# A change to a kernel

A Trainium2 kernel in raw Bass. Each change is traced through the code before it is run; then its result is given, and at the end why.

## The inputs

From the reference program:

~~~python
kernel_name = 'mk_prb_d1_jaxref_r8_406f87'
_drawn_inputs = setup_inputs
def setup_inputs(seed: int=0):
    np.random.seed(seed)
    _w = jnp.asarray
    def _L0_attn_setup():
        import jax, jax.numpy as jnp
        import numpy as np
        D_MODEL = 128
        H = 16
        BZ = 64
        key = jax.random.key(seed)
        ks = jax.random.split(key, 9)
        B, N = (4, 512)
        s = 1.0 / np.sqrt(D_MODEL)
        x = jax.random.normal(ks[0], (B, N, D_MODEL), jnp.float32)
        Wq = jax.random.normal(ks[1], (D_MODEL, D_MODEL), jnp.float32) * s
        Wk = jax.random.normal(ks[2], (D_MODEL, D_MODEL), jnp.float32) * s
        Wv = jax.random.normal(ks[3], (D_MODEL, D_MODEL), jnp.float32) * s
        Wo = jax.random.normal(ks[4], (D_MODEL, D_MODEL), jnp.float32) * s
        bq = jax.random.normal(ks[5], (D_MODEL,), jnp.float32) * 0.01
        bk = jax.random.normal(ks[6], (D_MODEL,), jnp.float32) * 0.01
        bv = jax.random.normal(ks[7], (D_MODEL,), jnp.float32) * 0.01
        bo = jax.random.normal(ks[8], (D_MODEL,), jnp.float32) * 0.01
        return {'x': x, 'Wq': Wq, 'bq': bq, 'Wk': Wk, 'bk': bk, 'Wv': Wv, 'bv': bv, 'Wo': Wo, 'bo': bo}
    _L0_attn_in = _L0_attn_setup()
    def _L0_ffn_setup():
        import jax, jax.numpy as jnp
        import numpy as np
        BS, L, D = (4, 256, 128)
        H, E, K = (8, 16, 2)
        HD = D // H
        I = 512 // H
        key = jax.random.key(seed)
        ks = jax.random.split(key, 10)
        s = lambda k, shp, fan: jax.random.normal(k, shp, jnp.float32) / np.sqrt(fan)
        return {'x': jax.random.normal(ks[0], (BS, L, D), jnp.float32), 'Wm': s(ks[1], (D, D), D), 'bm': jnp.zeros((D,), jnp.float32), 'expert_emb': jax.random.normal(ks[2], (HD, E), jnp.float32), 'W1': s(ks[3], (E, HD, I), HD), 'b1': jnp.zeros((E, I), jnp.float32), 'W2': s(ks[4], (E, I, HD), I), 'b2': jnp.zeros((E, HD), jnp.float32), 'Wo': s(ks[5], (D, D), D), 'bo': jnp.zeros((D,), jnp.float32)}
    _L0_ffn_in = _L0_ffn_setup()
    _d = {'L0_attn_x': _L0_attn_in['x'], 'L0_attn_Wq': _L0_attn_in['Wq'], 'L0_attn_bq': _L0_attn_in['bq'], 'L0_attn_Wk': _L0_attn_in['Wk'], 'L0_attn_bk': _L0_attn_in['bk'], 'L0_attn_Wv': _L0_attn_in['Wv'], 'L0_attn_bv': _L0_attn_in['bv'], 'L0_attn_Wo': _L0_attn_in['Wo'], 'L0_attn_bo': _L0_attn_in['bo'], 'L0_ffn_Wm': _L0_ffn_in['Wm'], 'L0_ffn_bm': _L0_ffn_in['bm'], 'L0_ffn_expert_emb': _L0_ffn_in['expert_emb'], 'L0_ffn_W1': _L0_ffn_in['W1'], 'L0_ffn_b1': _L0_ffn_in['b1'], 'L0_ffn_W2': _L0_ffn_in['W2'], 'L0_ffn_b2': _L0_ffn_in['b2'], 'L0_ffn_Wo': _L0_ffn_in['Wo'], 'L0_ffn_bo': _L0_ffn_in['bo']}
    _x0 = _d['L0_attn_x']
    _d['L0_attn_x'] = jax.random.normal(jax.random.fold_in(jax.random.key(seed), 1), (16, 512, 128), dtype=_x0.dtype)
    del _x0
    return _d
def setup_inputs(seed=0):
    import zlib
    import numpy as np
    out = dict(_drawn_inputs(seed))
    spreads = {'L0_ffn_bm': (0.0, 0.1),
     'L0_ffn_b1': (0.0, 0.1),
     'L0_ffn_b2': (0.0, 0.1),
     'L0_ffn_bo': (0.0, 0.1)}
    factors = {'L0_attn_bq': 38.231, 'L0_attn_bk': 64.0, 'L0_attn_bv': 5.843, 'L0_attn_bo': 6.164}
    for name, (base, spread) in spreads.items():
        noise = np.random.default_rng([zlib.crc32(name.encode()), seed]).standard_normal(out[name].shape)
        drawn = base * np.exp(spread * noise) if base else spread * noise
        out[name] = jnp.asarray(drawn.astype(out[name].dtype))
    for name, factor in factors.items():
        out[name] = (out[name] * factor).astype(out[name].dtype)
    return out
~~~

## The kernel

This version passes the check below. Parts that the changes do not touch are left out, as marked.

~~~python
from contextlib import ExitStack
import concourse.bass as bass
from concourse import mybir
F32 = mybir.dt.float32
BF16 = mybir.dt.bfloat16
U32 = mybir.dt.uint32
ALU = mybir.AluOpType
ACT = mybir.ActivationFunctionType
AX = mybir.AxisListType
B, N, D = 16, 512, 128
P = 128
NT = N // P
AH, AD = 16, 8
NG = AH // 2
BZ = 64
NBK = N // BZ
FH, FD = 8, 16
NE, HID = 16, 64
NTILE = NE * HID // P
EPS = 1e-5
SCALE = float(AD) ** -0.5
TERMS = [(0, 0), (0, 1), (0, 2), (1, 0), (1, 1), (2, 0)]
HEAD_DMAS = 2 * len(TERMS)
MXR = NG * NBK // 2
QK_ROWS = len(TERMS) * AD
HALF = 64
# ... lines 27 to 30 left out
GROUPS = FH * NTILE // 2
G_RING = 8
UNITS = [[(0, 0), (1, 128), (7, 320), (2, 512), (3, 768)], [(4, 0), (5, 256), (6, 512)]]
UNIT_WIDTH = [1024, 768]
# ... lines 35 to 40 left out
def key_range(i):
    if i == 0:
        return 0, N
# ... lines 44 to 58 stand in the diff
BEFORE_OUT_C = sum(k % 2 for gi in range(OUT_AT) for part in chunks_at(gi) for k in part)
class Count:
    def __init__(self):
        self.base, self.n = 0, 0
    def up(self, k=1):
        self.n += k
        return self.base + self.n
    @property
    def now(self):
        return self.base + self.n
def over_batches(eng, counts, prologue, body):
    prologue()
    before = [c.n for c in counts]
# ... lines 72 to 79 left out
    body(B - 2, True, False)
    body(B - 1, False, False)
def wait(eng, sem, value):
# ... lines 83 to 89 stand in the diff
        def ps(name, shape):
# ... lines 91 to 98 stand in the diff
        bo_sb = sb("bo", [P, D])
        emb_sb = sb("emb", [P, P])
        arena = sb("arena", [P, 2 * G_RING * 2 * N])
# ... lines 102 to 110 left out
        w1_st = sb("w1_st", [FFN_ROWS + 3, NE * HID], BF16)
        w2_sb = sb("w2", [P, NTILE, 32])
        b2_sb = sb("b2", [P, P])
# ... lines 114 to 120 stand in the diff
        idle = sb("idle", [P, 1])
        zero_col = sb("zero_col", [P, 1])
        stats = sb("stats", [P, NT, 6])
        mean_var = sb("mean_var", [P, NT, 2])
        var_eps = sb("var_eps", [P, NT])
        rstd = sb("rstd", [P, NT])
# ... lines 127 to 154 stand in the diff
        const_in = sem("const_in")
        made = sem("made")
        w1_split = sem("w1_split")
        w1_in = sem("w1_in")
        x_in, xr_in = sem("x_in"), sem("xr_in")
# ... lines 160 to 166 stand in the diff
        ring_full, ring_free = sem("ring_full"), sem("ring_free")
        u_full, u_free = sem("u_full"), sem("u_free")
# ... lines 169 to 176 stand in the diff
        x_rows = x.rearrange("(b t p) d -> b p t d", p=P, t=NT)
        out_rows = out.rearrange("(b t p) d -> b p t d", p=P, t=NT)
        loads = [
            (wm_sb[:, :], wm), (ident[:, :], ident_d), (wq_sb[:, :], wq), (wk_sb[:, :], wk),
            (bias3[:, 0:1], bq), (bias3[:, 1:2], bk), (bias3[:, 2:3], bm), (emb_sb[:, :], emb),
# ... lines 182 to 192 stand in the diff
            x_used, xr_used, c_seen, ring_seen = Count(), Count(), Count(), Count()
            q_s, k_s, t_s, g_s, m_s = Count(), Count(), Count(), Count(), Count()
            counts = [x_used, xr_used, c_seen, ring_seen, q_s, k_s, t_s, g_s, m_s]
            def load_x(b):
                wait(sp, xn_ready, x_used.now)
                x_used.up()
                sp.dma_start(xt[:, :, :], x_rows[b]).then_inc(x_in, 16)
            def restack_t():
# ... lines 201 to 207 stand in the diff
                        r = HALF * ab + AD * s
                        sp.dma_start(k_st[r:r + AD, ab, :, :],
                                     k_parts[HALF * ab:HALF * (ab + 1), part, :]).then_inc(k_in, 16)
            def restack_g():
                sp.wait_ge(g_split, g_s.up())
                for ab in range(2):
                    for part in range(3):
                        r = HALF * ab + NE * part
                        sp.dma_start(g_st[r:r + NE, :, :],
# ... lines 217 to 228 stand in the diff
                        r = HALF * ab + AD * s
                        sp.dma_start(k_dg[r:r + AD, :, N * ab:N * (ab + 1)],
                                     k_turned[HALF * ab:HALF * (ab + 1), part, :]).then_inc(kd_in, 16)
            def place_max():
                for h in range(2):
                    sp.wait_ge(m_split, m_s.up())
                    for ab in range(2):
                        for part in range(3):
                            r = HALF * ab + QK_ROWS + part
                            sp.dma_start(q_st[r:r + 1, 4 * h:4 * h + 4, :],
                                         m_parts[:, h, part, HALF * ab:HALF * (ab + 1)]).then_inc(m_in, 16)
                ring_seen.up(GROUPS + 2 * NG)
            def store(b, before):
                sp.wait_ge(c_free, c_seen.up(OUT_C + before))
                sp.dma_start(out_rows[b], y[:, :, :]).then_inc(y_out, 16)
            def prologue():
                load_x(0)
                for dst, src in loads:
                    sp.dma_start(dst, src).then_inc(const_in, 16)
                sp.wait_ge(made, N_MADE)
                for ab in range(2):
                    r = HALF * ab + QK_ROWS
                    sp.dma_start(k_dg[r:r + 3, :, N * ab:N * (ab + 1)], minus_d).then_inc(w1_in, 16)
                sp.wait_ge(w1_split, 1)
                for s, (_, part) in enumerate(TERMS):
                    sp.dma_start(w1_st[FD * s:FD * (s + 1), :], w1parts[0:FD, part, :]).then_inc(w1_in, 16)
                for part in range(3):
                    r = FFN_ROWS + part
# ... lines 257 to 263 stand in the diff
                c_seen.up(3 + CHUNK_C + 3)
            def body(b, more, more2):
                if more2:
                    load_x(b + 2)
                wait(sp, xb_ready, xr_used.now)
                xr_used.up()
# ... lines 270 to 276 stand in the diff
                store(b, BEFORE_OUT_C if more else 0)
                if more:
                    place_max()
                    c_seen.up(CHUNK_C - BEFORE_OUT_C + (3 if more2 else 0))
            over_batches(sp, counts, prologue, body)
            sp.wait_ge(y_out, 16 * B)
# ... lines 283 to 290 stand in the diff
            def power():
                pool.wait_ge(var_ready, var_s.up())
                nc.gpsimd.tensor_tensor(rstd[:, :], var_eps[:, :], minus_half[:, :], ALU.pow).then_inc(rstd_ready, 1)
            zeros = zero_col[:, :].broadcast_to([P, N])
            def split(src, parts, done):
                link(nc.gpsimd.tensor_tensor(parts[:, 0, :], src, zeros, ALU.add))
                link(nc.gpsimd.tensor_tensor(qk_tmp[:, :], src, parts[:, 0, :], ALU.subtract))
                link(nc.gpsimd.tensor_tensor(parts[:, 1, :], qk_tmp[:, :], zeros, ALU.add))
                nc.gpsimd.tensor_tensor(parts[:, 2, :], qk_tmp[:, :], parts[:, 1, :], ALU.subtract).then_inc(done, 1)
# ... lines 300 to 305 stand in the diff
                wait(pool, k_in, k_in_s.now)
                k_in_s.up(HEAD_DMAS * 16)
                pool.wait_ge(c_free, c_s.up())
                split(k32[:, :], k_parts, k_split)
                pool.wait_ge(k_split, k_s.up())
                wait(pool, kd_in, kd_in_s.now)
                kd_in_s.up(HEAD_DMAS * 16)
                for part in range(3):
                    ins = nc.gpsimd.tensor_tensor(
# ... lines 315 to 318 left out
            def gelu_phase(early):
                for j in range(FH):
                    pool.wait_ge(u_free, u_s.up(2))
                    nc.gpsimd.tensor_tensor(gated[:, 2 * j, :], gated[:, 2 * j, :], gated[:, 2 * j + 1, :],
                                            ALU.add).then_inc(halves_added, 1)
                    if early and j == 1:
                        power()
                c_s.up(CHUNK_C + (1 if early else 0))
            def prologue():
# ... lines 328 to 333 stand in the diff
                pool.wait_ge(made, N_MADE)
                nc.gpsimd.tensor_tensor(bo_sb[:, :], bo_two[:, 0, :], bo_two[:, 1, :], ALU.add).then_inc(made, 1)
                pool.wait_ge(made, N_MADE + 1)
                power()
                c_s.up()
                split_qk()
# ... lines 340 to 348 stand in the diff
                    c_s.up(SUM_C + OUT_C)
                    u_s.up()
                    gelu_phase(more2)
            over_batches(pool, counts, prologue, body)
        @block.scalar
        def _(act):
            ring_s, l2_s, g_s, s_s, c_s, o1_s = (Count() for _ in range(6))
            counts = [ring_s, l2_s, g_s, s_s, c_s, o1_s]
            def take_xnT():
                act.wait_ge(s_full, s_s.up())
                nc.scalar.activation(xnT[:, :], s_bank[:, :], ACT.Identity).then_inc(s_free, 1)
            def gate_exp():
                act.wait_ge(s_free, s_s.up())
                nc.scalar.activation(pz[:, :], z[:, :], ACT.Exp).then_inc(pz_ready, 1)
            def take_q():
                act.wait_ge(c_full, c_s.up())
                nc.scalar.activation(q32[:, :], c_bank[:, :], ACT.Identity, bias=bq_scaled[:, :],
                                     scale=SCALE).then_inc(c_free, 1)
            def take_k():
                act.wait_ge(c_full, c_s.up())
                nc.scalar.activation(k32[:, :], c_bank[:, :], ACT.Identity, bias=bias3[:, 1:2]).then_inc(c_free, 1)
            def copy_gates(n):
                act.wait_ge(g_full, g_s.up())
                if n >= 2:
                    act.wait_ge(u_free, l2_s.now + n - 1)
                nc.scalar.activation(gates[:, n % 2, :], g_bank[:, :], ACT.Identity).then_inc(g_free, 1)
# ... lines 375 to 381 stand in the diff
                            act.wait_ge(u_full, l2_s.now + (gi - G_RING) // 2 + 1)
                        nc.scalar.activation(hid[:, gi % G_RING, :, :], ring[:, gi % 2, :, :],
# ... lines 384 to 391 stand in the diff
                    if early and gi == K_AT:
                        take_k()
                l2_s.up(2 * FH)
# ... lines 395 to 406 left out
            def body(b, more, more2):
                for g in range(NG):
                    for n in range(2):
                        act.wait_ge(ring_full, ring_s.up())
                        at = n * UNIT_WIDTH[0]
                        src = ring[:, n, :, :].rearrange("p a n -> p (a n)")[:, 0:UNIT_WIDTH[n]]
# ... lines 413 to 425 left out
        def _(dve):
            step = Count()
            x_s, r_s, sf, cf, uf, gf, pz_s = (Count() for _ in range(7))
            m_s, t_s, g_s, t_in_s, g_in_s, m_in_s, xb_s, y_s, comb_s, v_s, o_s = (Count() for _ in range(11))
            counts = [step, x_s, r_s, sf, cf, uf, gf, pz_s, m_s, t_s, g_s, t_in_s, g_in_s, m_in_s, xb_s, y_s,
                      comb_s, v_s, o_s]
            def link(ins):
                ins.then_inc(dve_done, 1)
                dve.wait_ge(dve_done, step.up())
# ... lines 435 to 475 left out
            def route():
# ... lines 477 to 492 left out
                nc.vector.tensor_tensor(by_expert(c1), by_expert(z2), per_head(5), ALU.mult).then_inc(gate_ready, 1)
            def take_gates():
                dve.wait_ge(s_full, sf.up())
                nc.vector.tensor_copy(gT32[:, :], s_bank[:, :]).then_inc(s_free, 1)
                dve.wait_ge(s_free, sf.now)
                wait(dve, g_in, g_in_s.now)
                g_in_s.up(16 * 6)
                split(gT32[:, :], g_parts, dve_tmp[:, :], g_split)
# ... lines 501 to 512 stand in the diff
                dve.wait_ge(full, cnt.up())
                for i, col, n, width in REDUCES[c]:
                    at = g % 4 * NBK + i
# ... lines 516 to 518 left out
                ins.then_inc(free, 1)
            def take_mT(h):
                rows = slice(0, MXR)
                dve.wait_ge(s_full, sf.up())
                nc.vector.tensor_copy(mT32[:, :], s_bank[rows, 0:P]).then_inc(s_free, 1)
                dve.wait_ge(s_free, sf.now)
                wait(dve, m_in, m_in_s.now)
                m_in_s.up(16 * 6)
                split(mT32[:, :], m_parts[:, h, :, :], m_tmp[:, :], m_split)
                dve.wait_ge(m_split, m_s.up())
            def gate_half(n):
                dve.wait_ge(g_free, gf.up())
                dve.wait_ge(u_full, uf.up())
                nc.vector.tensor_tensor(gated[:, n, :], u_bank[:, :], gates[:, n % 2, :], ALU.mult).then_inc(u_free, 1)
            def take_comb():
                dve.wait_ge(c_full, cf.up())
                nc.vector.tensor_copy(combT[:, :], c_bank[:, :]).then_inc(c_free, 1)
            def take_o(grp):
                bank, full, free = ((u_bank, u_full, u_free), (g_bank, g_full, g_free))[grp]
                dve.wait_ge(full, uf.up() if grp == 0 else gf.now)
                nc.vector.tensor_copy(o_sb[:, grp, :], bank[:, :]).then_inc(free, 1)
# ... lines 540 to 566 stand in the diff
                        norm_stats()
                    if early and gi == NORM_AT:
                        normalise()
                    if early and gi == TURN_AT:
                        sf.up()
# ... lines 572 to 580 stand in the diff
                        take_mT(MAX_AT.index(gi))
                    if early and gi == T_AT:
                        take_t()
                if early:
                    take_logits()
            def prologue():
                nc.vector.memset(t_st[:, :, :], 1.0).then_inc(made, 1)
                nc.vector.memset(g_st[:, :, :].bitcast(U32), 0).then_inc(made, 1)
                nc.vector.memset(v_dg[:, :, :, :], 0.0).then_inc(made, 1)
                nc.vector.memset(mx[0][:, :], 0.0)
                nc.vector.memset(mx[1][:, :], 0.0)
                dve.wait_ge(made, N_MADE)
                for ab in range(2):
                    rows = slice(HALF * ab, HALF * (ab + 1))
# ... lines 595 to 608 left out
            def body(b, more, more2):
                if more:
                    split_t()
# ... lines 612 to 637 stand in the diff
            def turn_xn():
                pe.wait_ge(xn_ready, xn_s.up())
                claim(s_free, s_uses)
# ... lines 641 to 644 left out
            def project_t():
                pe.wait_ge(s_free, xnT_at[0])
                project(wm_sb, c_bank, c_free, c_uses, c_full)
                t_at[0] = c_uses.now
            def project(weight, bank, free, uses, full):
                claim(free, uses)
                mm(bank[:, :], weight[:, :], xnT[:, :], start=True, stop=True).then_inc(full, 1)
            def logits():
                pe.wait_ge(c_free, t_at[0])
# ... lines 654 to 657 left out
            def turn_gates():
                pe.wait_ge(gate_ready, gate_s.up())
                claim(s_free, s_uses)
                for j in range(NT):
                    ins = nc.tensor.transpose(s_bank[:, j * P:(j + 1) * P], c1[:, j * P:(j + 1) * P], ident[:, :])
                ins.then_inc(s_full, 1)
            def values():
                claim(s_free, s_uses)
                for m in range(NBK):
                    for ab in range(2):
                        ins = mm(s_bank[HALF * ab:HALF * (ab + 1), m * HALF:(m + 1) * HALF],
                                 xnT[:, m * BZ:(m + 1) * BZ], wv_sb[:, HALF * ab:HALF * (ab + 1)], start=True, stop=True)
                ins.then_inc(s_full, 1)
            def score_chunk(g, c):
                bank, full, free, uses = ((s_bank, s_full, s_free, s_uses), (c_bank, c_full, c_free, c_uses))[c % 2]
                claim(free, uses)
                for i, col in CHUNKS[c]:
# ... lines 675 to 681 stand in the diff
                claim(s_free, s_uses)
                nc.tensor.transpose(s_bank[:, 0:P], mx[h][:, :], ident[:, :]).then_inc(s_full, 1)
            def hidden(gi):
                h = HEAD_ORDER[gi // 4]
                for a in range(2):
# ... lines 687 to 701 stand in the diff
            def combine():
                pe.wait_ge(halves_added, added_s.up(FH))
                claim(c_free, c_uses)
# ... lines 705 to 709 left out
                ins.then_inc(c_full, 1)
            def shifted(g, n):
                for m, col in UNITS[n]:
                    for lo, width in query_runs(m):
                        bank, c0 = col // N, col % N
# ... lines 715 to 718 left out
            def attend(grp, ms):
                if 0 in ms:
                    claim((u_free, g_free)[grp], (u_uses, g_uses)[grp])
                bank = (u_bank, g_bank)[grp]
                for m in ms:
                    for lo, width in query_runs(m):
                        n = next(k for k in range(2) if m in [a for a, _ in UNITS[k]])
                        col = dict(UNITS[n])[m] + n * UNIT_WIDTH[0]
                        off = 0 if lo == 0 else BZ
                        for q in range(4):
                            ins = mm(bank[32 * q:32 * (q + 1), lo:lo + width], v_dg[:, m, 4 * grp + q, :],
                                     prob_half[grp][:, q, col + off:col + off + width],
# ... lines 731 to 753 stand in the diff
                        if gi < 2:
                            if with_out:
                                pe.wait_ge(prob_ready, prob_s.now + gi - 1)
                        else:
# ... lines 758 to 786 stand in the diff
                        turn_max(MAX_AT.index(gi))
                    if early and gi == T_AT:
                        project_t()
# ... lines 790 to 796 left out
            def prologue():
                pe.wait_ge(const_in, 16 * len(loads))
                pe.wait_ge(made, N_MADE)
# ... lines 800 to 802 left out
                project(wq_sb, c_bank, c_free, c_uses, c_full)
                project(wk_sb, c_bank, c_free, c_uses, c_full)
                turn_gates()
# ... lines 806 to 811 stand in the diff
                        pe.wait_ge(m_in, m_s.up(16 * 6))
                    for n in range(2):
                        if g == 0:
                            pe.wait_ge(hid_ready, hid_s.now + n - 1)
                        else:
                            pe.wait_ge(prob_ready, prob_s.now + 2 * g + n - 1)
                        shifted(g, n)
                    if g == 1:
                        combine()
                    if g >= 4:
# ... lines 822 to 836 stand in the diff
    import ml_dtypes as _ml
    import numpy as _np
    import concourse.bacc as _bacc
# ... lines 840 to 842 left out
    f32 = _np.float32
    def pair_cols(w):
# ... lines 845 to 852 stand in the diff
    b2 = _np.zeros((2, NE, FH // 2, FH // 2, 2, FD), f32)
    for hp in range(FH // 2):
        for ab in range(2):
# ... lines 856 to 863 left out
    for ab in range(2):
        for part in range(3):
            for e in range(NE):
                gate_spread[ab, NE * part + e, ab, e // 8, e % 8, :] = 1
    head_sum = _np.zeros((NE // 2, FD, 2, 2, FD), f32)
# ... lines 869 to 886 stand in the diff
    nc = _bacc.Bacc("TRN2", target_bir_lowering=False, num_devices=1)
    feed, args = {}, []
# ... lines 889 to 896 left out
~~~

## The check

Each version is built for the chip and then run in the instruction-level simulator with its race detector on. The run must end, and the outputs must be finite and agree with the reference within bounds. A version can fail by a data race, a semaphore race, a deadlock, NaN or inf, wrong values, a read of memory that it has not written, or a refusal by the build. The simulator fills memory that was never written with NaN and refuses most reads of bytes that still belong to an earlier tile.

## Change 1, to the kernel above

~~~diff
--- before.py
+++ after.py
@@ -44,15 +44,16 @@
     return BZ * (i - 1), BZ * min(i + 2, NBK)
 CHUNKS = [[(0, 0)], [(1, 0), (2, 192), (7, 384)], [(3, 0), (4, 192)], [(5, 0), (6, 192)]]
 REDUCES = [[(0, 0, 1, 512)], [(1, 0, 2, 192), (7, 384, 1, 128)], [(3, 0, 2, 192)], [(5, 0, 2, 192)]]
-FIRST_CHUNK = 6
-MAX_AT = (19, GROUPS - 1)
-LAG = 5
-OUT_AT = 8
+FIRST_CHUNK = 5
+MAX_AT = (18, GROUPS - 2)
+SECOND_AT = [5 + 28 * n // 15 for n in range(2 * FH)]
+TURN_O_AT, TURN_BACK_AT, OUT_AT = 5, 7, 9
 STATS_AT, NORM_AT = 12, 17
-TURN_AT = GROUPS - 2
-T_AT, Q_AT, K_AT = GROUPS, GROUPS + 2, GROUPS + 3
+TURN_AT = GROUPS - 3
+T_AT, Q_AT, K_AT = GROUPS - 1, GROUPS, GROUPS + 1
+STEPS = GROUPS + 2
 OUT_S, CHUNK_S, GATES_S = 1, 2 * NG + 2, 1
-OUT_C, CHUNK_C, SUM_C = 2, 2 * NG, 1
+OUT_C, CHUNK_C, SUM_C = 3, 2 * NG, 1
 def chunks_at(gi):
     here = [k for k in range(4 * NG) if FIRST_CHUNK + 3 * k // 4 == gi]
     return here[:1], here[1:]
@@ -83,7 +84,7 @@
     if not (isinstance(value, int) and value <= 0):
         eng.wait_ge(sem, value)
 def program(nc, x, wq, bq, wk, bk, wv, bv, wo_a, wm, bm, emb, w1b1, w2, b2, wo_f, bo_a, bo_f,
-            ident_d, gate_spread_d, head_sum_d, den_spread_d, rank_d, minus_d, out):
+            ident_d, gate_spread_d, head_sum_d, rank_d, minus_d, out):
     with ExitStack() as ctx:
         def sb(name, shape, dt=F32):
             return ctx.enter_context(nc.sbuf_tensor(name, shape, dt))
@@ -91,8 +92,7 @@
             return ctx.enter_context(nc.psum_tensor(name, shape, F32))
         def sem(name):
             return ctx.enter_context(nc.semaphore(name))
-        wq_sb, wk_sb, wv_sb, wm_sb, wof_sb = (sb(n, [P, D]) for n in ("wq", "wk", "wv", "wm", "wof"))
-        woa_sb = sb("woa", [P, 2, D])
+        wq_sb, wk_sb, wv_sb, wm_sb, woa_sb, wof_sb = (sb(n, [P, D]) for n in ("wq", "wk", "wv", "wm", "woa", "wof"))
         bias3 = sb("bias3", [P, 3])
         bq_scaled = sb("bq_scaled", [P, 1])
         bv_sb = sb("bv", [P, D])
@@ -114,7 +114,6 @@
         ident = sb("ident", [P, P])
         gate_spread = sb("gate_spread", [P, 4, P], BF16)
         head_sum = sb("head_sum", [P, 2, 32])
-        den_spread = sb("den_spread", [P, P])
         rank = sb("rank", [P, NT * FH * NE])
         minus_half = sb("minus_half", [P, NT])
         xt = sb("xt", [P, NT, D])
@@ -127,28 +126,32 @@
         xn = sb("xn", [P, NT, D])
         xnT = sb("xnT", [P, N])
         q32, k32, t32, gT32 = (sb(n, [P, N]) for n in ("q32", "k32", "t32", "gT32"))
-        qk_tmp, dve_tmp = sb("qk_tmp", [P, N]), sb("dve_tmp", [P, N])
+        qk_tmp = sb("qk_tmp", [P, N])
         q_parts, k_parts, t_parts, g_parts = (sb(n, [P, 3, N], BF16) for n in
                                               ("q_parts", "k_parts", "t_parts", "g_parts"))
         k_turned = sb("k_turned", [P, 3, N], BF16)
         rt = [P, NT * FH * NE]
-        z, pz, c1, one1, z2, one2 = (sb(n, rt) for n in ("z", "pz", "c1", "one1", "z2", "one2"))
+        z, pz, c1, z2 = (sb(n, rt) for n in ("z", "pz", "c1", "z2"))
+        gates = sb("gates", [P, 2, N])
+        one1, one2 = gates[:, 0, :], gates[:, 1, :]
+        dve_tmp = z2
         top = sb("top", [P, 8, NT * FH])
         t_st = sb("t_st", [FFN_ROWS + 3, FH, N], BF16)
         g_st = sb("g_st", [P, FH // 2, N], BF16)
         q_st = sb("q_st", [P, NG, N], BF16)
+        q_ch = sb("q_ch", [P, NG, N], BF16)
         k_st = sb("k_st", [P, 2, NG, N], BF16)
         k_dg = sb("k_dg", [P, NG, 2 * N], BF16)
         v_dg = sb("v_dg", [P, NBK, NG, 32])
-        gates = sb("gates", [P, 2, N])
         mx = [sb(f"mx{h}", [P, P]) for h in range(2)]
         mT32, m_tmp = sb("mT32", [MXR, P]), sb("m_tmp", [MXR, P])
         m_parts = sb("m_parts", [MXR, 2, 3, P], BF16)
         combT = sb("combT", [P, N])
         o_sb = sb("o_sb", [P, 2, N])
-        rden = sb("rden", [P, 2, N])
+        rden = sb("rden", [P, 2, NT * 8])
+        o_tok = sb("o_tok", [P, NT, D])
+        oT = sb("oT", [P, N])
         xr = sb("xr", [P, NT, D])
-        xb = sb("xb", [P, NT, D])
         y = sb("y", [P, NT, D])
         ring = ps("ring", [P, 2, 2, N])
         u_bank, g_bank, s_bank, c_bank = (ps(n, [P, N]) for n in ("u_bank", "g_bank", "s_bank", "c_bank"))
@@ -160,7 +163,7 @@
         var_ready, rstd_ready, xn_ready = sem("var_ready"), sem("rstd_ready"), sem("xn_ready")
         q_split, k_split = sem("q_split"), sem("k_split")
         t_split, g_split, m_split = sem("t_split"), sem("g_split"), sem("m_split")
-        t_in, g_in, q_in, k_in, m_in = (sem(n) for n in ("t_in", "g_in", "q_in", "k_in", "m_in"))
+        t_in, g_in, q_in, qc_in, k_in, m_in = (sem(n) for n in ("t_in", "g_in", "q_in", "qc_in", "k_in", "m_in"))
         pz_ready = sem("pz_ready")
         gate_ready = sem("gate_ready")
         v_ready = sem("v_ready")
@@ -169,8 +172,7 @@
         g_full, g_free = sem("g_full"), sem("g_free")
         s_full, s_free = sem("s_full"), sem("s_free")
         c_full, c_free = sem("c_full"), sem("c_free")
-        hid_ready, gated_ready, prob_ready = sem("hid_ready"), sem("gated_ready"), sem("prob_ready")
-        comb_ready, o_ready, on_ready = sem("comb_ready"), sem("o_ready"), sem("on_ready")
+        hid_ready, prob_ready = sem("hid_ready"), sem("prob_ready")
         k_turn, kd_in, halves_added = sem("k_turn"), sem("kd_in"), sem("halves_added")
         xb_ready, y_out = sem("xb_ready"), sem("y_out")
         dve_done, act_done, pool_done = sem("dve_done"), sem("act_done"), sem("pool_done")
@@ -182,11 +184,11 @@
             (w1raw[:, :], w1b1), (rank[:, :], rank_d.broadcast_to([P, NT * FH * NE])),
             (wv_sb[:, :], wv), (bv_sb[:, :], bv.broadcast_to([P, D])),
             (w2_sb[:, :, :], w2), (b2_sb[:, :], b2), (gate_spread[:, :, :], gate_spread_d),
-            (head_sum[:, :, :], head_sum_d), (den_spread[:, :], den_spread_d),
-            (wof_sb[:, :], wo_f), (woa_sb[:, :, :], wo_a),
+            (head_sum[:, :, :], head_sum_d),
+            (wof_sb[:, :], wo_f), (woa_sb[:, :], wo_a),
             (bo_two[:, 0, :], bo_a.broadcast_to([P, D])), (bo_two[:, 1, :], bo_f.broadcast_to([P, D])),
         ]
-        N_MADE = 8
+        N_MADE = 9
         block = ctx.enter_context(nc.Block())
         @block.sync
         def _(sp):
@@ -201,7 +203,15 @@
                 sp.wait_ge(t_split, t_s.up())
                 for s, (part, _) in enumerate(TERMS):
                     sp.dma_start(t_st[FD * s:FD * (s + 1), :, :], t_parts[:, part, :]).then_inc(t_in, 16)
-            def restack_k():
+            def stack_q(stacked, done):
+                for ab in range(2):
+                    for s, (part, _) in enumerate(TERMS):
+                        r = HALF * ab + AD * s
+                        sp.dma_start(stacked[r:r + AD, :, :],
+                                     q_parts[HALF * ab:HALF * (ab + 1), part, :]).then_inc(done, 16)
+            def restack_chunks():
+                sp.wait_ge(q_split, q_s.up())
+                stack_q(q_ch, qc_in)
                 sp.wait_ge(k_split, k_s.up())
                 for ab in range(2):
                     for s, (_, part) in enumerate(TERMS):
@@ -217,12 +227,7 @@
                                      g_parts[HALF * ab:HALF * (ab + 1), part, :]).then_inc(g_in, 16)
             def restack_q():
                 wait(sp, ring_full, ring_seen.now)
-                sp.wait_ge(q_split, q_s.up())
-                for ab in range(2):
-                    for s, (part, _) in enumerate(TERMS):
-                        r = HALF * ab + AD * s
-                        sp.dma_start(q_st[r:r + AD, :, :],
-                                     q_parts[HALF * ab:HALF * (ab + 1), part, :]).then_inc(q_in, 16)
+                stack_q(q_st, q_in)
                 sp.wait_ge(k_turn, k_s.now)
                 for ab in range(2):
                     for s, (_, part) in enumerate(TERMS):
@@ -257,7 +262,7 @@
                     sp.dma_start(w1_st[r:r + 1, :], w1parts[FD:FD + 1, part, :]).then_inc(w1_in, 16)
                 load_x(1)
                 restack_t()
-                restack_k()
+                restack_chunks()
                 restack_g()
                 restack_q()
                 place_max()
@@ -270,7 +275,7 @@
                 sp.dma_start(xr[:, :, :], x_rows[b]).then_inc(xr_in, 16)
                 if more:
                     restack_t()
-                    restack_k()
+                    restack_chunks()
                     restack_g()
                     restack_q()
                 c_seen.up(SUM_C)
@@ -283,8 +288,8 @@
         @block.gpsimd
         def _(pool):
             step = Count()
-            var_s, q_s, k_s, xr_s, q_in_s, k_in_s, c_s, kd_in_s, u_s = (Count() for _ in range(9))
-            counts = [step, var_s, q_s, k_s, xr_s, q_in_s, k_in_s, c_s, kd_in_s, u_s]
+            var_s, q_s, k_s, xr_s, q_in_s, k_in_s, c_s, kd_in_s, u_s, y_s, qc_in_s = (Count() for _ in range(11))
+            counts = [step, var_s, q_s, k_s, xr_s, q_in_s, k_in_s, c_s, kd_in_s, u_s, y_s, qc_in_s]
             def link(ins):
                 ins.then_inc(pool_done, 1)
                 pool.wait_ge(pool_done, step.up())
@@ -300,6 +305,8 @@
             def split_qk():
                 wait(pool, q_in, q_in_s.now)
                 q_in_s.up(HEAD_DMAS * 16)
+                wait(pool, qc_in, qc_in_s.now)
+                qc_in_s.up(HEAD_DMAS * 16)
                 pool.wait_ge(c_free, c_s.up())
                 split(q32[:, :], q_parts, q_split)
                 pool.wait_ge(q_split, q_s.up())
@@ -328,6 +335,7 @@
                 nc.gpsimd.memset(zero_col[:, :], 0.0).then_inc(made, 1)
                 nc.gpsimd.memset(minus_half[:, :], -0.5).then_inc(made, 1)
                 nc.gpsimd.memset(q_st[:, :, :].bitcast(U32), 0).then_inc(made, 1)
+                nc.gpsimd.memset(q_ch[:, :, :].bitcast(U32), 0).then_inc(made, 1)
                 nc.gpsimd.memset(k_st[:, :, :, :].bitcast(U32), 0).then_inc(made, 1)
                 nc.gpsimd.memset(k_dg[:, :, :].bitcast(U32), 0).then_inc(made, 1)
                 pool.wait_ge(const_in, 16 * len(loads))
@@ -340,9 +348,10 @@
                 gelu_phase(True)
             def body(b, more, more2):
                 pool.wait_ge(xr_in, xr_s.up(16))
-                pool.wait_ge(c_free, c_s.now)
+                wait(pool, y_out, y_s.now)
+                y_s.up(16)
                 for j in range(NT):
-                    ins = nc.gpsimd.tensor_tensor(xb[:, j, :], xr[:, j, :], bo_sb[:, :], ALU.add)
+                    ins = nc.gpsimd.tensor_tensor(y[:, j, :], xr[:, j, :], bo_sb[:, :], ALU.add)
                 ins.then_inc(xb_ready, 1)
                 if more:
                     split_qk()
@@ -375,7 +384,7 @@
             def gelu_phase(early):
                 s_s.up(CHUNK_S)
                 c_s.up(CHUNK_C)
-                for gi in range(GROUPS + LAG):
+                for gi in range(STEPS):
                     if gi < GROUPS:
                         act.wait_ge(ring_full, ring_s.up())
                         if gi >= G_RING and gi % 2 == 0:
@@ -384,8 +393,8 @@
                                              ACT.Gelu).then_inc(hid_ready, 1)
                     if early and gi == TURN_AT:
                         take_xnT()
-                    if gi >= LAG and (gi - LAG) % 2 == 0:
-                        copy_gates((gi - LAG) // 2)
+                    if gi + 1 in SECOND_AT:
+                        copy_gates(SECOND_AT.index(gi + 1))
                     if early and gi == Q_AT:
                         c_s.up()
                         take_q()
@@ -501,12 +510,12 @@
                 dve.wait_ge(g_split, g_s.up())
             def take_v():
                 dve.wait_ge(s_full, sf.up())
-                for m in range(NBK):
-                    for ab in range(2):
-                        rows = slice(HALF * ab, HALF * (ab + 1))
-                        src = s_bank[rows, m * HALF:(m + 1) * HALF].rearrange("p (g d) -> p g d", d=AD)
-                        bias = bv_sb[rows, HALF * ab:HALF * (ab + 1)].rearrange("p (g d) -> p g d", d=AD)
-                        ins = nc.vector.tensor_tensor(v_dg[rows, m, :, 16 * ab:16 * ab + AD], src, bias, ALU.add)
+                for ab in range(2):
+                    rows = slice(HALF * ab, HALF * (ab + 1))
+                    src = s_bank[rows, :].rearrange("p (m g d) -> p m g d", m=NBK, d=AD)
+                    bias = bv_sb[rows, HALF * ab:HALF * (ab + 1)].rearrange("p (g d) -> p g d", d=AD)
+                    ins = nc.vector.tensor_tensor(v_dg[rows, :, :, 16 * ab:16 * ab + AD], src,
+                                                  bias.unsqueeze(1).broadcast_to([HALF, NBK, NG, AD]), ALU.add)
                 ins.then_inc(s_free, 1)
             def take_max(g, c):
                 bank, full, free, cnt = ((s_bank, s_full, s_free, sf), (c_bank, c_full, c_free, cf))[c % 2]
@@ -540,27 +549,32 @@
             def normalise_o(grp):
                 bank, full, free, cnt = ((c_bank, c_full, c_free, cf), (s_bank, s_full, s_free, sf))[grp]
                 dve.wait_ge(full, cnt.up())
-                nc.vector.reciprocal(rden[:, grp, :], bank[:, :]).then_inc(free, 1)
-                dve.wait_ge(free, cnt.now)
-                nc.vector.tensor_tensor(o_sb[:, grp, :], o_sb[:, grp, :], rden[:, grp, :], ALU.mult).then_inc(on_ready, 1)
+                heads = bank[:, :].rearrange("p (j k r) -> p j k r", j=NT, r=16)
+                recip = rden[:, grp, :].rearrange("p (j k) -> p j k", j=NT)
+                link(nc.vector.reciprocal(recip, heads[:, :, :, AD]))
+                nc.vector.tensor_tensor(o_tok[:, :, HALF * grp:HALF * (grp + 1)].rearrange("p j (k d) -> p j k d", d=AD),
+                                        heads[:, :, :, 0:AD], recip.unsqueeze(3).broadcast_to([P, NT, 8, AD]),
+                                        ALU.mult).then_inc(free, 1)
+            def take_oT():
+                dve.wait_ge(c_full, cf.up())
+                nc.vector.tensor_copy(oT[:, :], c_bank[:, :]).then_inc(c_free, 1)
             def finish():
                 dve.wait_ge(xb_ready, xb_s.up())
-                wait(dve, y_out, y_s.now)
-                y_s.up(16)
                 dve.wait_ge(c_full, cf.up())
-                nc.vector.tensor_tensor(y[:, :, :].rearrange("p t d -> p (t d)"), c_bank[:, :],
-                                        xb[:, :, :].rearrange("p t d -> p (t d)"), ALU.add).then_inc(c_free, 1)
+                row = y[:, :, :].rearrange("p t d -> p (t d)")
+                nc.vector.tensor_tensor(row, c_bank[:, :], row, ALU.add).then_inc(c_free, 1)
             def gelu_phase(with_out, early):
-                half = 0
-                for gi in range(GROUPS + LAG):
+                for gi in range(STEPS):
                     if with_out and gi == 0:
                         normalise_o(0)
-                    if gi == 4:
+                    if gi == 3:
                         if with_out:
                             take_o(1)
                         take_v()
-                        if with_out:
-                            normalise_o(1)
+                    if with_out and gi == TURN_O_AT:
+                        normalise_o(1)
+                    if with_out and gi == TURN_BACK_AT:
+                        take_oT()
                     if with_out and gi == OUT_AT:
                         finish()
                     if early and gi == STATS_AT:
@@ -572,9 +586,8 @@
                     first, rest = chunks_at(gi)
                     for chunk in first:
                         take_max(chunk // 4, chunk % 4)
-                    if gi >= LAG and (gi - LAG) % 2 == 0:
-                        gate_half(half)
-                        half += 1
+                    if gi in SECOND_AT:
+                        gate_half(SECOND_AT.index(gi))
                     for chunk in rest:
                         take_max(chunk // 4, chunk % 4)
                     if gi in MAX_AT:
@@ -612,26 +625,28 @@
                     route()
                     cf.up(2)
                 take_comb()
+                if more:
+                    take_gates()
                 take_o(0)
                 if more:
-                    take_gates()
                     gf.up()
                     gelu_phase(True, more2)
                 else:
                     gf.up()
+                    normalise_o(0)
                     take_o(1)
-                    normalise_o(0)
                     normalise_o(1)
+                    take_oT()
                     finish()
             over_batches(dve, counts, prologue, body)
         @block.tensor
         def _(pe):
             mm = nc.tensor.matmul
-            xnT_at, t_at = [None], [None]
+            xnT_at, t_at, o1_at = [None], [None], [None]
             xn_s, s_uses, c_uses, u_uses, g_uses, ring_uses = (Count() for _ in range(6))
-            gate_s, hid_s, prob_s, added_s, t_in_s, g_in_s, q_s, k_s, m_s, kd_s, on_s = (Count() for _ in range(11))
+            gate_s, hid_s, prob_s, added_s, t_in_s, g_in_s, q_s, qc_s, k_s, m_s, kd_s = (Count() for _ in range(11))
             counts = [xn_s, s_uses, c_uses, u_uses, g_uses, ring_uses, gate_s, hid_s, prob_s, added_s, t_in_s, g_in_s,
-                      q_s, k_s, m_s, kd_s, on_s]
+                      q_s, qc_s, k_s, m_s, kd_s]
             def claim(free, uses):
                 wait(pe, free, uses.now)
                 uses.up()
@@ -675,7 +690,7 @@
                     lo, hi = key_range(i)
                     for ab in range(2):
                         ins = mm(bank[HALF * ab:HALF * (ab + 1), col:col + hi - lo],
-                                 q_st[:, g, i * BZ:(i + 1) * BZ], k_st[:, ab, g, lo:hi], start=True, stop=True)
+                                 q_ch[:, g, i * BZ:(i + 1) * BZ], k_st[:, ab, g, lo:hi], start=True, stop=True)
                 ins.then_inc(full, 1)
             def turn_max(h):
                 pe.wait_ge(c_free, c_uses.now)
@@ -687,15 +702,16 @@
                     t = 2 * (gi % 4) + a
                     ins = mm(ring[:, gi % 2, a, :], w1_st[:, t * P:(t + 1) * P], t_st[:, h, :], start=True, stop=True)
                 ins.then_inc(ring_full, 1)
-            def second(n):
+            def spread_gates(n):
                 h, u = HEAD_ORDER[n // 2], n % 2
                 claim(g_free, g_uses)
                 mm(g_bank[:, :], gate_spread[0:HALF + GATE_ROWS, 2 * (h % 2) + u, :], g_st[0:HALF + GATE_ROWS, h // 2, :],
                    start=True, stop=True).then_inc(g_full, 1)
+            def second(n):
                 claim(u_free, u_uses)
                 pe.wait_ge(hid_ready, hid_s.now + 2 * (n + 1))
                 for a in range(4):
-                    t = 4 * u + a
+                    t = 4 * (n % 2) + a
                     slot = (2 * n + a // 2) % G_RING
                     ins = mm(u_bank[32 * a:32 * (a + 1), :], w2_sb[:, t, :], hid[:, slot, a % 2, :], start=True, stop=True)
                 ins.then_inc(u_full, 1)
@@ -731,23 +747,30 @@
                                      start=(m == 0), stop=(m == NBK - 1), skip_group_check=True)
                 if NBK - 1 in ms:
                     ins.then_inc((u_full, g_full)[grp], 1)
-            def spread_den(grp):
+            def turn_o(grp):
                 bank, full, free, uses = ((c_bank, c_full, c_free, c_uses), (s_bank, s_full, s_free, s_uses))[grp]
                 claim(free, uses)
                 pe.wait_ge((u_free, g_free)[grp], (u_uses, g_uses)[grp].now)
-                mm(bank[:, :], den_spread[:, :], o_sb[:, grp, :], start=True, stop=True).then_inc(full, 1)
+                for j in range(NT):
+                    ins = nc.tensor.transpose(bank[:, j * P:(j + 1) * P], o_sb[:, grp, j * P:(j + 1) * P], ident[:, :])
+                ins.then_inc(full, 1)
+                if grp == 1:
+                    o1_at[0] = s_uses.now
+            def turn_back():
+                pe.wait_ge(s_free, o1_at[0])
+                claim(c_free, c_uses)
+                for j in range(NT):
+                    ins = nc.tensor.transpose(c_bank[:, j * P:(j + 1) * P], o_tok[:, j, :], ident[:, :])
+                ins.then_inc(c_full, 1)
             def project_out():
                 claim(c_free, c_uses)
-                pe.wait_ge(on_ready, on_s.up(2))
                 for j in range(NT):
                     tok = slice(j * P, (j + 1) * P)
                     mm(c_bank[:, tok], combT[:, tok], wof_sb[:, :], start=True, stop=False)
-                    for grp in range(2):
-                        ins = mm(c_bank[:, tok], o_sb[:, grp, tok], woa_sb[:, grp, :], start=False, stop=(grp == 1))
+                    ins = mm(c_bank[:, tok], oT[:, tok], woa_sb[:, :], start=False, stop=True)
                 ins.then_inc(c_full, 1)
             def gelu_phase(with_out, early):
-                half = 0
-                for gi in range(GROUPS + LAG):
+                for gi in range(STEPS):
                     if gi < GROUPS:
                         if gi == 0:
                             pe.wait_ge(t_in, t_in_s.up(16 * len(TERMS)))
@@ -758,29 +781,33 @@
                             pe.wait_ge(hid_ready, hid_s.now + gi - 1)
                         hidden(gi)
                     if with_out:
-                        if gi < 4:
-                            attend(1, [2 * gi, 2 * gi + 1])
-                            if gi == 0:
-                                spread_den(0)
+                        if gi < 2:
+                            attend(1, range(4 * gi, 4 * gi + 4))
+                        if gi == 0:
+                            turn_o(0)
+                    if gi == 3:
+                        values()
+                    if with_out:
+                        if gi == TURN_O_AT:
+                            turn_o(1)
+                        if gi == TURN_BACK_AT:
+                            turn_back()
                         if gi == OUT_AT:
                             project_out()
-                    if gi == 4:
-                        values()
-                        if with_out:
-                            spread_den(1)
-                    if gi == LAG:
+                    if gi == SECOND_AT[0] - 1:
                         pe.wait_ge(g_in, g_in_s.up(16 * 6))
                     if gi == FIRST_CHUNK:
+                        pe.wait_ge(qc_in, qc_s.up(16 * HEAD_DMAS))
                         pe.wait_ge(k_in, k_s.up(16 * HEAD_DMAS))
-                        pe.wait_ge(q_in, q_s.up(16 * HEAD_DMAS))
                     if early and gi == TURN_AT:
                         turn_xn()
                     first, rest = chunks_at(gi)
                     for chunk in first:
                         score_chunk(chunk // 4, chunk % 4)
-                    if gi >= LAG and (gi - LAG) % 2 == 0:
-                        second(half)
-                        half += 1
+                    if gi in SECOND_AT:
+                        second(SECOND_AT.index(gi))
+                    if gi + 1 in SECOND_AT:
+                        spread_gates(SECOND_AT.index(gi + 1))
                     for chunk in rest:
                         score_chunk(chunk // 4, chunk % 4)
                     if gi in MAX_AT:
@@ -806,6 +833,7 @@
                 pe.wait_ge(w1_in, 16 * 11)
                 gelu_phase(False, True)
             def body(b, more, more2):
+                pe.wait_ge(q_in, q_s.up(16 * HEAD_DMAS))
                 pe.wait_ge(kd_in, kd_s.up(16 * HEAD_DMAS))
                 for g in range(NG):
                     if g % 4 == 0:
@@ -822,15 +850,17 @@
                         if g == 4:
                             pe.wait_ge(prob_ready, prob_s.now + 8)
                         attend(0, [2 * (g - 4), 2 * (g - 4) + 1])
+                    if more and g == 6:
+                        turn_gates()
                 prob_s.up(2 * NG)
                 if more:
-                    turn_gates()
                     gelu_phase(True, more2)
                 else:
                     pe.wait_ge(prob_ready, prob_s.now)
                     attend(1, range(NBK))
-                    spread_den(0)
-                    spread_den(1)
+                    turn_o(0)
+                    turn_o(1)
+                    turn_back()
                     project_out()
             over_batches(pe, counts, prologue, body)
 def kernel(**inputs):
@@ -845,8 +875,6 @@
         return w.reshape(-1, NG, 2, AD).transpose(0, 2, 3, 1).reshape(-1, D)
     wv = a["L0_attn_Wv"].reshape(D, NG, 2, AD).transpose(0, 2, 1, 3).reshape(D, D)
     bv = a["L0_attn_bv"].reshape(NG, 2, AD).transpose(1, 0, 2).reshape(1, D)
-    wo_a = _np.zeros((4, 2, 16, 2, D), f32)
-    wo_a[:, :, :AD] = a["L0_attn_Wo"].reshape(2, 4, 2, AD, D).transpose(1, 2, 3, 0, 4)
     wm = a["L0_ffn_Wm"].reshape(D, FH, FD).transpose(0, 2, 1).reshape(D, D)
     bm = a["L0_ffn_bm"].reshape(FH, FD).T.reshape(D, 1)
     emb = _np.zeros((FD, FH // 2, 2, 2, NE, FH // 2), f32)
@@ -869,18 +897,15 @@
     for o in range(FD):
         for ab in range(2):
             head_sum[:, o, ab, ab, o] = 1
-    den_spread = _np.zeros((8, 16, 8, 16), f32)
-    for k in range(8):
-        den_spread[k, AD, k, :] = 1
     arrays = {
         "x": a["L0_attn_x"].reshape(B * N, D),
         "wq": pair_cols(a["L0_attn_Wq"]), "bq": pair_cols(a["L0_attn_bq"]).reshape(D, 1),
         "wk": pair_cols(a["L0_attn_Wk"]), "bk": pair_cols(a["L0_attn_bk"]).reshape(D, 1),
-        "wv": wv, "bv": bv, "wo_a": wo_a.reshape(P, 2, D), "wm": wm, "bm": bm,
+        "wv": wv, "bv": bv, "wo_a": a["L0_attn_Wo"], "wm": wm, "bm": bm,
         "emb": emb.reshape(P, P), "w1b1": w1b1, "w2": w2.reshape(P, NTILE, 32), "b2": b2.reshape(P, P),
         "wo_f": a["L0_ffn_Wo"], "bo_a": a["L0_attn_bo"].reshape(1, D), "bo_f": a["L0_ffn_bo"].reshape(1, D),
         "ident": _np.eye(P, dtype=f32), "gate_spread": gate_spread.reshape(P, 4, P),
-        "head_sum": head_sum.reshape(P, 2, 32), "den_spread": den_spread.reshape(P, P),
+        "head_sum": head_sum.reshape(P, 2, 32),
         "rank": _np.tile(_np.repeat(_np.arange(NE, 0, -1, dtype=f32), FH // 2), 2 * NT).reshape(1, NT * FH * NE),
         "minus": _np.full((3, NG * N), -1, _ml.bfloat16),
     }
~~~

### Trace

1. Hunks in diff order.
   - Constants: `FIRST_CHUNK`, `MAX_AT`, `SECOND_AT`, `TURN_*`, `STEPS`, `OUT_C` 2→3.
   - Parameters and SBUF: `den_spread`, `xb`, own `dve_tmp`/`one1`/`one2` go; `q_ch`, `o_tok`, `oT` arrive; `rden`, `woa_sb` shrink.
   - Semaphores: `qc_in` added; `on_ready` and unused ones dropped. `N_MADE` 8→9.
   - sync: `stack_q` into `q_ch` (`qc_in`) and `q_st` (`q_in`).
   - gpsimd: waits on `qc_in` and `y_out`; the residual sum goes to `y`.
   - scalar: `copy_gates` follows `SECOND_AT`.
   - vector: `take_v` merged, `normalise_o` token-major, `take_oT`, in-place `finish`, `take_gates` earlier.
   - tensor: `spread_gates` split from `second`, `turn_o`, `turn_back`, `turn_gates` at g == 6.
   - host: `wo_a` is plain Wo.

2. Schedule. GROUPS = 8·8/2 = 32, STEPS = 34. `5 + 28 * n // 15` gives 5, 6, 8, 10, 12, 14, 16, 18, 19, 21, 23, 25, 27, 29, 31, 33: all 16 are distinct and below 34. `second(n)` needs hidden groups 2n and 2n+1: n=0 at 5 needs 1, n=8 at 19 needs 17, n=15 at 33 needs 31. Scalar at gi=8 waits for `second(0)` (step 5), at 12 for `second(2)` (step 8), at 30 for `second(11)` (step 25). All lie earlier.

3. Chunks: k=0,1 at 5; 2 at 6; 3 at 7; 4,5 at 8; 6 at 9; 7 at 10; 15 at 16; 31 at 28. `MAX_AT` 18 follows k=15; `TURN_AT` 29 follows k=31. Before the xn turn stand values, 16 even chunks and one max turn, which is `CHUNK_S` = 18. Steps 31, 32 and 33 for T, Q and K fit in 34.

4. Do `s_bank` orders agree? TensorE: gates (g=6), values (3), `turn_o(1)` (5), chunk 0, and so on. VectorE: `take_gates`, `take_v` at 3, `normalise_o(1)` at 5, chunk 0. They agree. `c_bank` on TensorE: combine, `turn_o(0)`, chunk 1, `turn_back` (7), chunk 3, chunk 5, `project_out` (9), chunk 7. VectorE has the same sequence. `BEFORE_OUT_C` counts 1, 3, 5 = 3, so the store waits for 3 + 3 = 6 further `c_free` counts, the sixth being `finish`. In the last batch 3 + 0 matches turn, turn back, output.

5. Can `turn_o(1)` hang? Its `g_uses.now` at step 5 already includes `spread_gates(0)` of step 4, so it waits for scalar's `copy_gates(0)`. Scalar does that in its step 4, after Gelu 4, and needs only `g_full`. `spread_gates(0)` claims `g_free` from `take_o(1)`, done at vector step 3. No cycle. Later, `copy_gates(2)` in scalar step 7 needs `gate_half(0)` of vector step 5; `copy_gates(15)` at 32 needs `gate_half(13)` at 29.

6. `attend(1, range(4 * gi, 4 * gi + 4))`: at gi=0, blocks 0..3 are read with `prob_s.now - 1`, that is 15 of 16 probabilities. Blocks 0, 1, 7, 2, 3 belong to unit 0, and the missing sixteenth is unit 1 of pair 7. At gi=1 the wait is for all 16, and blocks 4..7 follow. Closed by `UNITS`.

7. `take_v` overwrites `v_dg` at step 3 while `attend(1)` read it at steps 0 and 1. The write waits on `s_full` of `values`, issued afterwards. The Trainium skill's TensorE page states that matmuls start and complete in program order, so those reads have finished. Operands: PSUM (m g d) = 8·8·8, bias with step 0 over m, output steps 256, 32, 1. Three free dimensions each, one PSUM input.

8. `normalise_o`: after the transposes, column 16k+r holds head k's row r; the denominator is r = 8. Output column 64·grp + 8k + d with k = 2q + ab equals head·8 + d, which is plain Wo row order; the old reshape (2,4,2,AD,D) names the same heads. `link` orders the reciprocal before the multiply, which the skill says a same-engine read after write needs. `free` is raised by the last PSUM reader.

9. `turn_back` reads `o_tok`: group 1 is covered by `pe.wait_ge(s_free, o1_at[0])`, set after the claim raised `s_uses`; group 0 by the `c_free` claim. `project_out`'s claim covers `take_oT` and `take_comb`, so the removed `on_ready` is replaced. The next rewrites of `o_sb`, `o_tok`, `oT` follow full semaphores from later TensorE work.

10. Is `q_ch` overwritten early? The stack waits for `q_split`, which follows `c_free` of `take_q`, which follows the q projection, issued after chunk 31. `q_st` is rewritten only after `ring_full` counts 32 + 16 = 48, the last shifted product. `q_parts` is rewritten after both `q_in` and `qc_in` reach 192. TensorE waits for `qc_in` at step 5 and `q_in` at body start, each before the next increments can be issued. Rows 48..63 of `q_ch` come from the new memset; pool's 6 counted memsets plus vector's 3 make `N_MADE` 9.

11. Aliases. `one1`/`one2` lie in `gates`: scalar's new copies follow the chain route, `g_split`, `g_in`, `g_full`; old readers are on vector before route. `dve_tmp = z2`: width 512 both; `take_gates` waits for `s_full`, itself after `gate_ready`, so route's last read has ended. `split_t` precedes route.

12. `y`: gpsimd waits `y_out` ≥ 16·b before writing batch b, the store having read `y` by then; `finish` waits `xb_ready`. `xr` reload waits on `xb_ready` too. The dropped gpsimd `c_free` wait protected `xb`, which is gone. Sync issues the store of batch b-1 before the `xr` load of b, so nothing circles.

13. `turn_gates` at g=6 now stands before the last pairs. It needs `gate_ready`, from route, from scalar's `gate_exp`. Where scalar calls `gate_exp` is in left-out lines; were it after the pair loop, TensorE would stop there. Nothing printed shows that placement, and scalar's body opens with the pair loop while the logits are taken at the previous phase's end. `take_gates` before `take_o(0)` matches the new order.

14. Space: removed 512+512+2048+4096+3840+2048 = 13056 bytes, added 8192+2048+2048 = 12288; it shrinks by 768. Load counts use `len(loads)`.

15. No printed line leaves an unordered access, and the counts balance. The riskiest new access is `turn_back` reading `o_tok`, closed by the `s_free` wait at `o1_at[0]` with the `c_free` claim. What remains is the unseen place of `gate_exp`, a possible hang. The forecast is a pass.

Verdict before the run: it passes the check (chance of passing: 77 in 100).

### Result

The version passed the check.

## Why change 1 passed

A near version read memory that it had not written, or went out of bounds:

~~~text
RuntimeError: Attempt to read data for sbuf tensor q_ch (id: 54) accessed memory that's partially uninitialized
~~~

From that version to this one:

~~~diff
--- before.py
+++ after.py
@@ -189,5 +189,5 @@
             (bo_two[:, 0, :], bo_a.broadcast_to([P, D])), (bo_two[:, 1, :], bo_f.broadcast_to([P, D])),
         ]
-        N_MADE = 8
+        N_MADE = 9
         block = ctx.enter_context(nc.Block())
         @block.sync
@@ -289,6 +289,6 @@
         def _(pool):
             step = Count()
-            var_s, q_s, k_s, xr_s, q_in_s, k_in_s, c_s, kd_in_s, u_s, y_s = (Count() for _ in range(10))
-            counts = [step, var_s, q_s, k_s, xr_s, q_in_s, k_in_s, c_s, kd_in_s, u_s, y_s]
+            var_s, q_s, k_s, xr_s, q_in_s, k_in_s, c_s, kd_in_s, u_s, y_s, qc_in_s = (Count() for _ in range(11))
+            counts = [step, var_s, q_s, k_s, xr_s, q_in_s, k_in_s, c_s, kd_in_s, u_s, y_s, qc_in_s]
             def link(ins):
                 ins.then_inc(pool_done, 1)
@@ -306,4 +306,6 @@
                 wait(pool, q_in, q_in_s.now)
                 q_in_s.up(HEAD_DMAS * 16)
+                wait(pool, qc_in, qc_in_s.now)
+                qc_in_s.up(HEAD_DMAS * 16)
                 pool.wait_ge(c_free, c_s.up())
                 split(q32[:, :], q_parts, q_split)
@@ -334,4 +336,5 @@
                 nc.gpsimd.memset(minus_half[:, :], -0.5).then_inc(made, 1)
                 nc.gpsimd.memset(q_st[:, :, :].bitcast(U32), 0).then_inc(made, 1)
+                nc.gpsimd.memset(q_ch[:, :, :].bitcast(U32), 0).then_inc(made, 1)
                 nc.gpsimd.memset(k_st[:, :, :, :].bitcast(U32), 0).then_inc(made, 1)
                 nc.gpsimd.memset(k_dg[:, :, :].bitcast(U32), 0).then_inc(made, 1)
~~~

The easiest break was in the new copy `q_ch`. With 6 terms of 8 rows, `stack_q` fills rows 0..47 and 64..111. `score_chunk` reads `q_ch[:, g, i * BZ:(i + 1) * BZ]`, all 128 partitions, so rows 48..63 and 112..127 must already hold something. The line that keeps this right is `nc.gpsimd.memset(q_ch[:, :, :].bitcast(U32), 0).then_inc(made, 1)`, with `N_MADE = 9` counting six Pool memsets and three vector ones.

The near version lacks that memset and counts 8. Its message names `q_ch` as "partially uninitialized", which fits those 32 rows; the message does not name the reading instruction, likely the first `score_chunk` matmul. The rule, that a version can fail by a read of bytes never written, comes from the check and the message.

The near version also lacked `wait(pool, qc_in, qc_in_s.now)`. That wait has no part in this fault, and the rewrite of `q_parts` is ordered even without it: TensorE waits for `qc_in` at `FIRST_CHUNK`, before the next q projection, and gpsimd waits for the `c_free` of the `take_q` that follows that projection before `split` writes.

On a chip. No chip run of this version is shown, and a pass in the simulator leaves that open.

The trace in hindsight. Step 10 decided it: it names the `q_ch` padding, the new memset, the count 6 + 3 = 9, and the 192 that both `q_in` and `qc_in` must reach before `q_parts` is rewritten. It lists rows 48..63; the same memset also serves 112..127. Step 15 ranked `o_tok` as the riskiest access, while the near run points to `q_ch`. Step 13 rested on left-out lines for `gate_exp`; the completed run settles that `turn_gates` at `g == 6` does not hang.

To carry over. When a stacked operand gets a second copy, check that the copy inherits everything the first had: the memset of its padding rows with its count, and an ordering of the shared source's next rewrite after the copy's own DMAs, by a direct wait or through another engine's wait.
